# A change to a kernel

A Trainium2 kernel in Tile for eight cores. Each change is traced through the code before it is run; then its result is given, and at the end why.

## The inputs

From the reference program:

~~~python
kernel_name = 'mk_macaron_d1_jaxref_r8_f296b4'
~~~

The reference program's inputs, by name, type and shape, before any split over the cores:

~~~text
L0_attn_x: bfloat16 [4, 512, 128]
L0_attn_wq: bfloat16 [128, 16, 64]
L0_attn_bq: bfloat16 [16, 64]
L0_attn_wk: bfloat16 [128, 16, 64]
L0_attn_bk: bfloat16 [16, 64]
L0_attn_wv: bfloat16 [128, 16, 64]
L0_attn_bv: bfloat16 [16, 64]
L0_attn_wo: bfloat16 [16, 64, 128]
L0_attn_bo: bfloat16 [128]
L0_ffn_gate_w: bfloat16 [128, 8]
L0_ffn_gate_b: bfloat16 [8]
L0_ffn_w1: bfloat16 [8, 128, 512]
L0_ffn_b1: bfloat16 [8, 512]
L0_ffn_w2: bfloat16 [8, 512, 128]
L0_ffn_b2: bfloat16 [8, 128]
L0_ffn_ln_g: bfloat16 [128]
L0_ffn_ln_b: bfloat16 [128]
~~~

## The kernel

This version passes the check below.

~~~python
import concourse.bass as bass
from concourse import mybir
from concourse.libnrt import get_dma_mask_from_physical, logical_to_physical_core_id
AF = mybir.ActivationFunctionType
OP = mybir.AluOpType
BF = mybir.dt.bfloat16
F32 = mybir.dt.float32
ET = mybir.EngineType
EPS_LN = 1e-5
EPS_Z = 1e-6
TEMP = 0.9
NE = 8
def input_shard_spec():
    return {"L0_attn_x": ("core_a", ("core_b", "hbm"), None), "L0_attn_wo": (("core_b", "hbm"), None, None)}
def _route(arm, rank):
    lg = arm.logical
    node = arm.node_id_4
    me = logical_to_physical_core_id(lg, node, trn_type="TRN2")
    dst = logical_to_physical_core_id(lg - lg % 8 + rank, node, trn_type="TRN2")
    mask = get_dma_mask_from_physical(me, dst)
    return dict(pid=dst % 8, routing_id=arm.pa.rid, dma_engine_mask=mask), bin(mask).count("1")
def kernel(tc, ins, outs):
    nc = tc.nc
    V, S, G, T = nc.vector, nc.scalar, nc.gpsimd, nc.tensor
    out = outs[0]
    ins = {k: v[tuple(slice(None) for _ in v.shape)] for k, v in ins.items()}
    nosync = mybir.DependencyInfo(mybir.DependencyClass.NoSync, mybir.DependencyReason.DATA)
    def behind(i, after):
        tc.add_manual_dep(i.ins, after.ins.name, nosync, reason="issue order")
    with (
        tc.sbuf_pool(name="const", bufs=1) as cp,
        tc.sbuf_pool(name="work", bufs=4) as wp,
        tc.sbuf_pool(name="hid", bufs=8) as hp,
        tc.sbuf_pool(name="small", bufs=6) as sp,
        tc.psum_pool(name="big", bufs=4) as pbig,
        tc.psum_pool(name="py", bufs=2) as py,
        tc.psum_pool(name="pf", bufs=1) as pf,
        tc.psum_pool(name="pm", bufs=1) as pm,
    ):
        def row_bc(ap, n, p=128):
            return ap.rearrange("(o d) -> o d", o=1).to_broadcast([p, n])
        def ctile(shape, dt, name):
            return cp.tile(shape, dt, name=name)
        x0 = ctile([128, 2, 128], BF, "x0")
        w1s = ctile([128, NE, 512], BF, "w1s")
        w1 = ctile([128, NE, 512], BF, "w1")
        w2 = ctile([128, NE, 4, 128], BF, "w2")
        gwb = ctile([128, 8], BF, "gwb")
        gbt = ctile([128, 8], BF, "gbt")
        b2sb = ctile([8, 128], BF, "b2sb")
        lng_b = ctile([128, 128], BF, "lng_b")
        lnb_b = ctile([128, 128], BF, "lnb_b")
        bo_b = ctile([128, 128], BF, "bo_b")
        bq_r = ctile([64, 128], BF, "bq_r")
        mone = ctile([128, 1], F32, "mone")
        bkv = ctile([128, 512], BF, "bkv")
        wk = ctile([128, 1024], BF, "wk")
        wv = ctile([128, 1024], BF, "wv")
        wq = ctile([128, 1024], BF, "wq")
        wo = ctile([128, 2, 128], BF, "wo")
        wtile = ctile([128, 512], BF, "wtile")
        idf = ctile([128, 128], F32, "idf")
        idb = ctile([128, 128], BF, "idb")
        mt = ctile([128, 128], BF, "mt")
        mhalf = ctile([128, 1], F32, "mhalf")
        xn = ctile([128, 4, 128], F32, "xn")
        ones = ctile([128, 128], BF, "ones")
        dum = ctile([128, 1], F32, "dum")
        gw = ctile([128, 8], F32, "gw")
        gp = ctile([128, 128], F32, "gp")
        lnb_h = ctile([128, 128], F32, "lnb_h")
        ind = ctile([64, 4, 128], BF, "ind")
        selz = ctile([16, 8, 2, 64], BF, "selz")
        ksb = ctile([128, 2, 8, 16], BF, "ksb")
        kvp = ctile([128, 2, 4, 136], BF, "kvp")
        kvr = ctile([128, 2, 4, 136], BF, "kvr")
        w2s = ctile([128, 2, 2, 128], BF, "w2s")
        gath = nc.dram_tensor("gath", [2, 8, 128, 128], BF)[:, :, :, :]
        x1 = ctile([128, 2, 128], F32, "x1")
        x2 = ctile([128, 2, 128], F32, "x2")
        x1b = ctile([128, 2, 128], F32, "x1b")
        xo = ctile([128, 2, 128], BF, "xo")
        xaT = ctile([128, 2, 128], BF, "xaT")
        km = ctile([128, 2, 1024], BF, "km")
        vv = ctile([128, 2, 1024], BF, "vv")
        qm = ctile([128, 2, 8, 128], BF, "qm")
        qz = ctile([128, 2, 8, 128], BF, "qz")
        W2 = ctile([128, 2, 8, 128], BF, "W2")
        late = [G.memset(bkv[:], 1.0), G.memset(bq_r[:], 1.0)]
        V.memset(gbt[:], 0.0)
        P = nc.sync
        def ld_w1(e):
            P.dma_start(out=w1s[:, e:e + 2], in_=ins["L0_ffn_w1"][e:e + 2].rearrange("e d f -> d e f"))
        def ld_w2(e):
            P.dma_start(out=w2[:, e:e + 2], in_=ins["L0_ffn_w2"][e:e + 2].rearrange("e (p j) d -> p e j d", j=4))
        P.dma_start(out=x0[:], in_=ins["L0_attn_x"].rearrange("b p d -> p b d"))
        ld_w1(0)
        P.dma_start(out=gwb[:], in_=ins["L0_ffn_gate_w"])
        P.dma_start(out=w1[127:128], in_=ins["L0_ffn_b1"].rearrange("(o e) f -> o e f", o=1))
        ld_w1(2)
        P.dma_start(out=gbt[127:128], in_=ins["L0_ffn_gate_b"].rearrange("(o e) -> o e", o=1))
        ld_w1(4)
        ld_w2(0)
        ld_w1(6)
        ld_w2(2)
        ld_w2(4)
        P.dma_start(out=b2sb[:], in_=ins["L0_ffn_b2"])
        ld_w2(6)
        P.dma_start(out=lng_b[:], in_=row_bc(ins["L0_ffn_ln_g"], 128))
        P.dma_start(out=lnb_b[:], in_=row_bc(ins["L0_ffn_ln_b"], 128))
        P.dma_start(out=wk[:], in_=ins["L0_attn_wk"].rearrange("f h d -> f (h d)"))
        P.dma_start(out=bkv[0:33:32], in_=ins["L0_attn_bk"].rearrange("(a h) d -> a (h d)", a=2))
        P.dma_start(out=bkv[64:97:32], in_=ins["L0_attn_bv"].rearrange("(a h) d -> a (h d)", a=2))
        P.dma_start(out=wv[:], in_=ins["L0_attn_wv"].rearrange("f h d -> f (h d)"))
        P.dma_start(out=bo_b[:], in_=row_bc(ins["L0_attn_bo"], 128))
        P.dma_start(out=wq[:], in_=ins["L0_attn_wq"].rearrange("f h d -> f (h d)"))
        bq_f = ins["L0_attn_bq"].rearrange("(c t) d -> c (t d)", t=2)
        P.dma_start(out=bq_r[0:4, :], in_=bq_f[0:4])
        P.dma_start(out=bq_r[32:36, :], in_=bq_f[4:8])
        P.dma_start(out=wo[:], in_=ins["L0_attn_wo"].rearrange("(c t) m f -> (t m) c f", t=2))
        class Blk:
            pass
        last_pow = [None]
        def rstd(mv):
            ve = sp.tile([128, 1], F32, name="ve")
            V.tensor_scalar(ve[:], mv[:, 1:2], EPS_LN, None, op0=OP.add)
            r = sp.tile([128, 1], F32, name="rstd")
            last_pow[0] = G.tensor_tensor(r[:], ve[:], mhalf[:], op=OP.pow)
            return r
        def stats(xap):
            st = sp.tile([128, 6], F32, name="st")
            V.bn_stats(st[:], xap)
            mv = sp.tile([128, 2], F32, name="mv")
            V.bn_aggr(mv[:], st[:])
            return mv, rstd(mv)
        def prep(e, act):
            ps = pbig.tile([128, 512], F32, name="big")
            T.matmul(ps[:], mt[:], w1s[:, e, :], start=True, stop=True)
            if act:
                S.copy(w1[0:127, e], ps[0:127])
            else:
                V.tensor_copy(w1[0:127, e], ps[0:127])
        def normed(*a):
            run(normed_steps(*a))
        def normed_steps(k, i, xb, mv, r):
            V.tensor_scalar(xn[:, i, 0:127], xb[:, 0:127], mv[:, 0:1], r[:], op0=OP.subtract, op1=OP.mult)
            yield
            k.tp = pm.tile([128, 128], F32, name="m")
            T.transpose(k.tp[:], xn[:, i], idf[:])
            k.xT = wp.tile([128, 128], BF, name="xT")
            V.tensor_copy(k.xT[:], k.tp[:])
            yield
            k.xTf = wp.tile([128, 128], F32, name="xTf")
            S.copy(k.xTf[:], k.tp[:])
            yield
        def gates(k, pool, name):
            lg = pool.tile([128, 8], F32, name=name)
            T.matmul(lg[:], k.xTf[:], gw[:], start=True, stop=True)
            yield
            mx = sp.tile([128, 8], F32, name="mx")
            V.max(mx[:], lg[:])
            nb = sp.tile([128, 1], F32, name="nb")
            V.tensor_scalar(nb[:], mx[:, 0:1], mx[:, 1:2], -0.5 / TEMP, op0=OP.add, op1=OP.mult)
            kh = sp.tile([128, 8], F32, name="kh")
            V.tensor_scalar(kh[:], lg[:], mx[:, 1:2], 0.5, op0=OP.is_ge, op1=OP.mult)
            th = sp.tile([128, 8], F32, name="th")
            S.activation(th[:], lg[:], AF.Tanh, scale=1.0 / TEMP, bias=nb[:])
            yield
            k.p = sp.tile([128, 8], F32, name="p")
            V.scalar_tensor_tensor(k.p[:], th[:], 1.0, kh[:], op0=OP.add, op1=OP.mult)
            k.acc = wp.tile([128, 128], F32, name="acc")
            yield
        def up(k, e):
            k.h = getattr(k, "h", {})
            hps = pbig.tile([128, 4, 128], F32, name="big")
            for j in range(4):
                T.matmul(hps[:, j], w1[:, e, :].rearrange("d (p j) -> d j p", j=4)[:, j, :], k.xT[:], start=True, stop=True, skip_group_check=True)
            k.h[e] = hp.tile([128, 4, 128], BF, name="hT")
            return S.activation(k.h[e][:], hps[:], AF.Gelu)
        def dmm(k, e, big=False):
            y = pbig.tile([128, 128], F32, name="big") if big else py.tile([128, 128], F32, name="y")
            for j in range(4):
                T.matmul(y[:], k.h[e][:, j], w2[:, e, j], start=(j == 0), stop=(j == 3))
            return y
        def dacc(k, e, first, y, acc=None):
            acc = k.acc if acc is None else acc
            if first:
                V.tensor_scalar(acc[:], y[:], k.p[:, e:e + 1], None, op0=OP.mult)
            else:
                V.scalar_tensor_tensor(acc[:], y[:], k.p[:, e:e + 1], acc[:], op0=OP.mult, op1=OP.add)
        def down(k, e, first, big=False, acc=None):
            dacc(k, e, first, dmm(k, e, big), acc)
        def pT(k, pool=pm, name="m", act=False):
            ptp = pool.tile([8, 128], F32, name=name)
            T.transpose(ptp[:], k.p[:], idf[:])
            k.pT = sp.tile([8, 128], BF, name="pT")
            (S.copy if act else V.tensor_copy)(k.pT[:], ptp[:])
        def bmm(k):
            yb = pf.tile([128, 128], F32, name="f")
            T.matmul(yb[:], k.pT[:], b2sb[:], start=True, stop=True)
            return yb
        def bias2(acc, yb):
            V.tensor_tensor(acc[:], yb[:], acc[:], op=OP.add)
        def finish(k, xres, dst):
            xb2 = wp.tile([128, 128], F32, name="xb2")
            G.tensor_tensor(xb2[:], xres, lnb_h[:], op=OP.add)
            st = sp.tile([128, 6], F32, name="st")
            V.bn_stats(st[:], k.acc[:])
            yield
            mv = sp.tile([128, 2], F32, name="mv")
            V.bn_aggr(mv[:], st[:])
            yield
            r = rstd(mv)
            t = wp.tile([128, 128], F32, name="t")
            V.scalar_tensor_tensor(t[:], k.acc[:], mv[:, 0:1], gp[:], op0=OP.subtract, op1=OP.mult)
            yield
            V.scalar_tensor_tensor(dst, t[:], r[:], xb2[:], op0=OP.mult, op1=OP.add)
            yield
        def ln2(b):
            st = sp.tile([128, 6], F32, name="st")
            V.bn_stats(st[:], x1[:, b])
            G.tensor_tensor(x1b[:, b], x1[:, b], bo_b[:], op=OP.add)
            yield
            mv = sp.tile([128, 2], F32, name="mv")
            V.bn_aggr(mv[:], st[:])
            yield
            r = rstd(mv)
            yield
            xnb = wp.tile([128, 128], BF, name="xnb")
            V.tensor_scalar(xnb[:], x1[:, b], mv[:, 0:1], r[:], op0=OP.subtract, op1=OP.mult)
            yield
            tp = pm.tile([128, 128], BF, name="m")
            T.transpose(tp[:], xnb[:], idb[:])
            yield
            V.tensor_copy(xaT[:, b], tp[:])
            yield
        def chain1(k, b):
            yield from finish(k, x0[:, b], x1[:, b])
            yield from ln2(b)
        def exps(ps):
            e = wp.tile([128, 512], BF, name="e")
            S.activation(e[:], ps, AF.Exp, bias=mone[:])
            return e
        def phi(dst, ps, e):
            V.scalar_tensor_tensor(dst, e[:], 1.0, ps, op0=OP.min, op1=OP.max)
        def kvbias(gs):
            pss = []
            for g in gs:
                ps = pbig.tile([128, 512], F32, name="big")
                pss.append(ps)
                n = 2 if g < 2 else 1
                T.matmul(ps[:], ones[32 * g:32 * g + n, :], bkv[32 * g:32 * g + n, :], start=True, stop=False, tile_position=(32 * g, 0), skip_group_check=True)
            return pss
        def kvmain(b, gs, pss):
            for ps, g in zip(pss, gs):
                h = slice((g % 2) * 512, (g % 2) * 512 + 512)
                T.matmul(ps[:], xaT[:, b], (wk, wv)[g // 2][:, h], start=False, stop=True, skip_group_check=True)
        def qbias(hs):
            pss = []
            for h in hs:
                ps = pbig.tile([128, 4, 128], F32, name="big")
                pss.append(ps)
                T.matmul(ps[:], bq_r[32 * h:32 * h + 5, :], ind[32 * h:32 * h + 5], start=True, stop=False, tile_position=(32 * h, 0), skip_group_check=True)
            return pss
        def qmain(b, hs, pss):
            for h, ps in zip(hs, pss):
                for c in range(4 * h, 4 * h + 4):
                    T.matmul(ps[:, c % 4], wq[:, c * 128:(c + 1) * 128], xaT[:, b], start=False, stop=True, skip_group_check=True)
            return [ps[:].rearrange("p c t -> p (c t)") for ps in pss]
        def qhalf(b, h):
            return qmain(b, (h,), qbias((h,)))[0]
        def qdst(b, h):
            return qm[:, b, 4 * h:4 * h + 4].rearrange("p c t -> p (c t)")
        def half(h):
            return slice(512 * h, 512 * h + 512)
        def kvacc(b):
            for h in range(2):
                kvps = pbig.tile([128, 4, 64], F32, name="big") if b else py.tile([128, 4, 64], F32, name="y")
                for c in range(4 * h, 4 * h + 4):
                    for t in range(2):
                        s = slice(c * 128 + 64 * t, c * 128 + 64 * t + 64)
                        T.matmul(kvps[64 * t:64 * t + 64, c % 4], vv[:, b, s], km[:, b, s], start=True, stop=True, tile_position=(0, 64 * t), skip_group_check=True)
                S.copy(kvp[:, b, 2 * h:2 * h + 2, 0:128], kvps[:].rearrange("p (q c) d -> p q (c d)", q=2))
                yield
            ksp = pm.tile([128, 8], F32, name="m")
            for c in range(8):
                T.matmul(ksp[:, c:c + 1], km[:, b, c * 128:(c + 1) * 128], ones[:, 0:1], start=True, stop=True, skip_group_check=True)
            V.tensor_copy(kvp[:, b, :, 128:136], ksp[:].unsqueeze(1).to_broadcast([128, 4, 8]))
            yield
        def kvsend(cc, b):
            for arm in tc.SwitchCoreId([ET.Pool], n=256):
                rank = arm.logical % 8
                tot = 0
                for d in (1, 2, 3, 0):
                    q = (rank + d) % 4
                    rt, n = _route(arm, rank // 4 * 4 + q)
                    tot += n
                    cc.remote_dma(kvr[:, b, rank % 4], kvp[:, b, q], remote_sem=cc.sems[b], **rt)
                cc.wait_inc(cc.sems[b], tot, acquire=[kvr[:, b]])
        def ksums(b):
            for t in range(2):
                r = slice(64 * t, 64 * t + 64)
                with nc.allow_low_precision("bf16 matmul operand"):
                    V.tensor_reduce(ksb[r, b].rearrange("p c h -> p (c h)")[:, t:127 + t:18], kvr[r, b, :, 128:136].rearrange("p s c -> p c s"), axis=mybir.AxisListType.X, op=OP.add)
        def w2mm(b):
            w2p = py.tile([128, 2, 128], F32, name="y")
            for c in range(2):
                for s in range(4):
                    for t in range(2):
                        r = slice(64 * t, 64 * t + 64)
                        T.matmul(w2p[r, c], kvr[r, b, s, 64 * c:64 * c + 64], wo[r, c], start=(s == 0), stop=(s == 3), tile_position=(64 * t, 64 * t), skip_group_check=True)
            S.copy(w2s[:, b], w2p[:])
        def w2send(cc, b):
            for arm in tc.SwitchCoreId([ET.Pool], n=256):
                rank = arm.logical % 8
                tot = 0
                for d in (1, 2, 3, 0):
                    rt, n = _route(arm, rank // 4 * 4 + (rank + d) % 4)
                    tot += n
                    cc.remote_dma(W2[:, b, 2 * (rank % 4):2 * (rank % 4) + 2], w2s[:, b], remote_sem=cc.sems[4 + b], **rt)
                cc.wait_inc(cc.sems[4 + b], tot, acquire=[W2[:, b]])
        def zfac(b):
            den = pf.tile([128, 16], F32, name="f")
            for c in range(8):
                T.matmul(den[:], qm[:, b, c], ksb[:, b, c], start=(c == 0), stop=(c == 7))
            yield
            de = sp.tile([128, 16], F32, name="de")
            V.tensor_scalar(de[:], den[:], EPS_Z, None, op0=OP.add)
            z = sp.tile([128, 16], F32, name="z")
            V.reciprocal(z[:], de[:])
            zp = pf.tile([16, 128], F32, name="f")
            T.transpose(zp[:], z[:], idf[:])
            yield
            zT = sp.tile([16, 128], BF, name="zT")
            V.tensor_copy(zT[:], zp[:])
            yield
            zrs = []
            for h in range(2):
                zr = py.tile([128, 4, 128], F32, name="y") if b == 0 else pf.tile([128, 4, 128], F32, name="f") if h == 0 else pm.tile([128, 4, 128], F32, name="m")
                for c in range(4 * h, 4 * h + 4):
                    T.matmul(zr[:, c % 4], selz[:, c].rearrange("p t d -> p (t d)"), zT[:], start=True, stop=True, skip_group_check=True)
                zrs.append(zr)
            yield
            for h in range(2):
                V.tensor_tensor(qz[:, b, 4 * h:4 * h + 4], qm[:, b, 4 * h:4 * h + 4], zrs[h][:], op=OP.mult)
                yield
        def attn_mm(b):
            at = py.tile([128, 128], F32, name="y")
            for c in range(8):
                T.matmul(at[:], qz[:, b, c], W2[:, b, c], start=(c == 0), stop=(c == 7))
            return at
        def attn_add(b, at):
            V.tensor_tensor(x2[:, b], at[:], x1b[:, b], op=OP.add)
        def run(g):
            for _ in g:
                pass
        def fill(n, pool=None):
            ps = pm.tile([128, 512], F32, name="m") if pool == "m" else pf.tile([128, 512], F32, name="f")
            for _ in range(n):
                T.matmul(ps[:], wtile[:, 0:128], wtile[:], start=True, stop=True, skip_group_check=True)
        def step(g, n=1):
            for _ in range(n):
                next(g, None)
        with tc.manual_schedule(engines={ET.DVE, ET.Activation, ET.PE}):
            V.memset(idf[:], 0.0)
            i0 = G.affine_select(out=idf[:], in_=idf[:], pattern=[[-1, 128]], compare_op=OP.not_equal, fill=1.0, base=0, channel_multiplier=1)
            V.memset(wtile[:], 0.0)
            V.memset(dum[:], 0.0)
            S.activation(dum[:], dum[:], AF.Gelu)
            V.memset(mhalf[:], -0.5)
            V.memset(xn[:, :, 127:128], 1.0)
            V.memset(ones[:], 1.0)
            V.memset(mone[:], -1.0)
            V.tensor_copy(idb[:], idf[:])
            i1 = G.affine_select(out=mt[:], in_=idb[:], pattern=[[0, 128]], compare_op=OP.not_equal, fill=-1.0, base=-127, channel_multiplier=1)
            G.memset(mt[:, 127:128], 0.0)
            with tc.collective(replica_groups=[list(range(8))], shared_outs=[kvr[:], W2[:], gath[:]], sems=6) as cc:
                fill(6)
                kA, kB = Blk(), Blk()
                mA, rA = stats(x0[:, 0])
                mB, rB = stats(x0[:, 1])
                for m in late:
                    behind(m, last_pow[0])
                behind(G.memset(selz[:], 1.0), last_pow[0])
                G.affine_select(out=selz[:], in_=selz[:], pattern=[[-2, 8], [-1, 2], [0, 64]], compare_op=OP.is_equal, fill=0.0, base=0, channel_multiplier=1)
                behind(G.memset(ksb[:], 0.0), last_pow[0])
                behind(G.memset(ind[:], 1.0), last_pow[0])
                for g in (0, 32):
                    G.affine_select(out=ind[g:g + 4], in_=ind[g:g + 4], pattern=[[-1, 4], [0, 128]], compare_op=OP.is_equal, fill=0.0, base=0, channel_multiplier=1)
                prep(0, True)
                prep(1, True)
                normed(kA, 0, x0[:, 0], mA, rA)
                gps = pf.tile([128, 8], F32, name="f")
                T.matmul(gps[:], mt[:], gwb[:], start=True, stop=False)
                T.matmul(gps[:], idb[96:128], gbt[96:128], start=False, stop=True, tile_position=(96, 0))
                V.tensor_copy(gw[:], gps[:])
                nB = normed_steps(kB, 1, x0[:, 1], mB, rB)
                step(nB)
                prep(2, False)
                up(kA, 0)
                step(nB)
                gA, gB = gates(kA, pf, "f"), gates(kB, pm, "m")
                step(gA)
                up(kA, 1)
                step(gA)
                step(nB)
                up(kA, 2)
                prep(3, False)
                up(kB, 0)
                run(gA)
                prep(4, False)
                down(kA, 0, True)
                up(kA, 3)
                prep(5, True)
                down(kA, 1, False)
                up(kA, 4)
                prep(6, False)
                down(kA, 2, False)
                pT(kA)
                up(kA, 5)
                prep(7, True)
                down(kA, 3, False)
                up(kA, 6)
                bias2(kA.acc, bmm(kA))
                down(kA, 4, False)
                up(kA, 7)
                step(gB)
                V.tensor_scalar(gp[:], lng_b[:], 0.5, None, op0=OP.mult)
                down(kA, 5, False)
                up(kB, 1)
                step(gB)
                down(kA, 6, False)
                chA, chB = chain1(kA, 0), chain1(kB, 1)
                run(gB)
                up(kB, 2)
                V.tensor_scalar(lnb_h[:], lnb_b[:], 0.5, None, op0=OP.mult)
                down(kA, 7, False)
                pT(kB)
                step(chA, 3)
                up(kB, 3)
                down(kB, 0, True)
                b1 = wp.tile([128, 128], F32, name="acc1")
                up(kB, 4)
                down(kB, 1, True, False, b1)
                step(chA)
                up(kB, 5)
                down(kB, 2, False)
                step(chA)
                up(kB, 6)
                down(kB, 3, False, False, b1)
                step(chA, 2)
                down(kB, 4, False)
                up(kB, 7)
                down(kB, 5, False, False, b1)
                step(chA)
                ybB = bmm(kB)
                down(kB, 6, False)
                kvA = kvbias((0, 1, 2, 3))
                step(chA)
                bias2(b1, ybB)
                step(chA)
                down(kB, 7, False, False, b1)
                V.tensor_tensor(kB.acc[:], kB.acc[:], b1[:], op=OP.add)
                kvmain(0, (0, 1, 2, 3), kvA)
                step(chB)
                eka = [exps(kvA[h][:]) for h in range(2)]
                for h in range(2):
                    S.copy(vv[:, 0, half(h)], kvA[2 + h][:])
                step(chB)
                phi(km[:, 0, half(0)], kvA[0][:], eka[0])
                step(chB)
                fill(3)
                phi(km[:, 0, half(1)], kvA[1][:], eka[1])
                step(chB)
                qa = [qhalf(0, 0)]
                ac = kvacc(0)
                step(ac, 2)
                step(chB, 3)
                step(ac)
                kvsend(cc, 0)
                qa.append(qhalf(0, 1))
                eqa = [exps(q) for q in qa]
                fill(2)
                step(chB)
                phi(qdst(0, 0), qa[0], eqa[0])
                step(chB)
                kb = kvbias((0, 1))
                w2mm(0)
                w2send(cc, 0)
                step(chB)
                kvmain(1, (0, 1), kb)
                ekb = [exps(kb[h][:]) for h in range(2)]
                vb = kvbias((2,))
                ksums(0)
                phi(qdst(0, 1), qa[1], eqa[1])
                zA = zfac(0)
                step(zA)
                kvmain(1, (2,), vb)
                S.copy(vv[:, 1, half(0)], vb[0][:])
                step(zA)
                fill(1, "m")
                phi(km[:, 1, half(0)], kb[0][:], ekb[0])
                vb = kvbias((3,))
                step(zA, 2)
                phi(km[:, 1, half(1)], kb[1][:], ekb[1])
                qb = qbias((0, 1))
                kvmain(1, (3,), vb)
                S.copy(vv[:, 1, half(1)], vb[0][:])
                qb = qmain(1, (0, 1), qb)
                eqb = [exps(q) for q in qb]
                step(zA, 2)
                attn_add(0, attn_mm(0))
                kA, kB = Blk(), Blk()
                st = sp.tile([128, 6], F32, name="st")
                V.bn_stats(st[:], x2[:, 0])
                ac = kvacc(1)
                step(ac, 2)
                S.activation(dum[:], dum[:], AF.Gelu)
                mA = sp.tile([128, 2], F32, name="mv")
                V.bn_aggr(mA[:], st[:])
                step(ac)
                rA = rstd(mA)
                kvsend(cc, 1)
                fill(4)
                phi(qdst(1, 0), qb[0], eqb[0])
                nA = normed_steps(kA, 2, x2[:, 0], mA, rA)
                step(nA)
                phi(qdst(1, 1), qb[1], eqb[1])
                ksums(1)
                run(nA)
                zB = zfac(1)
                step(zB)
                w2mm(1)
                w2send(cc, 1)
                gA, gB = gates(kA, pbig, "big"), gates(kB, pm, "m")
                fA, fB = finish(kA, x2[:, 0], xo[:, 0]), finish(kB, x2[:, 1], xo[:, 1])
                def store(b):
                    for arm in tc.SwitchCoreId([ET.Pool], n=256):
                        rank = arm.logical % 8
                        rt, n = _route(arm, 0)
                        cc.remote_dma(gath[b, rank], xo[:, b], remote_sem=cc.sems[2 + b], **rt)
                        if b == 1 and rank == 0:
                            tot = 0
                            me = logical_to_physical_core_id(arm.logical, arm.node_id_4, trn_type="TRN2")
                            for s in range(8):
                                src = logical_to_physical_core_id(arm.logical + s, arm.node_id_4, trn_type="TRN2")
                                tot += bin(get_dma_mask_from_physical(src, me)).count("1")
                            for i in range(2):
                                cc.wait_inc(cc.sems[2 + i], tot, acquire=[gath[i]])
                up(kA, 0)
                step(zB)
                up(kA, 1)
                step(gA)
                step(zB, 2)
                step(gA)
                up(kA, 2)
                step(zB)
                y0 = dmm(kA, 0)
                up(kA, 3)
                step(gA)
                step(zB)
                up(kA, 4)
                dacc(kA, 0, True, y0)
                up(kA, 5)
                attn_add(1, attn_mm(1))
                st = sp.tile([128, 6], F32, name="st")
                V.bn_stats(st[:], x2[:, 1])
                mB = sp.tile([128, 2], F32, name="mv")
                V.bn_aggr(mB[:], st[:])
                rB = rstd(mB)
                pT(kA, pbig, "big")
                a1 = wp.tile([128, 128], F32, name="acc1")
                down(kA, 1, True, False, a1)
                up(kA, 6)
                y2 = dmm(kA, 2)
                up(kA, 7)
                y3 = dmm(kA, 3, True)
                ybA = bmm(kA)
                y4 = dmm(kA, 4)
                dacc(kA, 2, False, y2)
                nB = normed_steps(kB, 3, x2[:, 1], mB, rB)
                step(nB)
                dacc(kA, 3, False, y3, a1)
                dacc(kA, 4, False, y4)
                run(nB)
                down(kA, 5, False, False, a1)
                y6 = dmm(kA, 6, True)
                up(kB, 0)
                dacc(kA, 6, False, y6)
                bias2(a1, ybA)
                step(gB)
                up(kB, 1)
                step(gB)
                down(kA, 7, False, False, a1)
                up(kB, 2)
                y0 = dmm(kB, 0)
                run(gB)
                V.tensor_tensor(kA.acc[:], kA.acc[:], a1[:], op=OP.add)
                step(fA)
                up(kB, 3)
                dacc(kB, 0, True, y0)
                step(fA)
                up(kB, 4)
                a1 = wp.tile([128, 128], F32, name="acc1")
                down(kB, 1, True, False, a1)
                step(fA)
                pT(kB)
                up(kB, 5)
                down(kB, 2, False)
                up(kB, 6)
                down(kB, 3, False, False, a1)
                step(fA)
                store(0)
                up(kB, 7)
                down(kB, 4, False)
                down(kB, 5, False, True, a1)
                ybB = bmm(kB)
                down(kB, 6, False, True)
                bias2(a1, ybB)
                down(kB, 7, False, True, a1)
                V.tensor_tensor(kB.acc[:], kB.acc[:], a1[:], op=OP.add)
                run(fB)
                store(1)
        for arm in tc.SwitchCoreId([ET.SP, ET.Activation], n=256):
            if arm.logical % 8 == 0:
                o = out.rearrange("(a b) s d -> b a s d", b=2)
                for b in range(2):
                    (nc.scalar, nc.sync)[b].dma_start(out=o[b], in_=gath[b].rearrange("(a q) p d -> a (q p) d", a=2))
~~~

## The check

Each version is built for the chip and then run in the instruction-level simulator with its race detector on. The run must end, and the outputs must be finite and agree with the reference within bounds. A version can fail by a data race, a semaphore race, a deadlock, NaN or inf, wrong values, a read of memory that it has not written, or a refusal by the build. The simulator fills memory that was never written with NaN and refuses most reads of bytes that still belong to an earlier tile. Tile gives a tile its slot at its first write; tiles of one tag take their slots in the order in which the code first writes them, while other ready work may be reordered; a deadlock over slots is found when the kernel is built.

## Change 1, to the kernel above

~~~diff
--- before.py
+++ after.py
@@ -122,10 +122,8 @@
             pass
         last_pow = [None]
         def rstd(mv):
-            ve = sp.tile([128, 1], F32, name="ve")
-            V.tensor_scalar(ve[:], mv[:, 1:2], EPS_LN, None, op0=OP.add)
             r = sp.tile([128, 1], F32, name="rstd")
-            last_pow[0] = G.tensor_tensor(r[:], ve[:], mhalf[:], op=OP.pow)
+            last_pow[0] = G.tensor_scalar(r[:], mv[:, 1:2], EPS_LN, -0.5, op0=OP.add, op1=OP.pow)
             return r
         def stats(xap):
             st = sp.tile([128, 6], F32, name="st")
~~~

### Trace

1. The diff has one hunk, in `rstd(mv)`. It removes the tile `ve` (pool `small`, bufs=6, tag `ve`, [128,1] F32) and the Vector add of `EPS_LN`. It replaces the GpSimd `tensor_tensor(r, ve, mhalf, op=OP.pow)` by one GpSimd `tensor_scalar(r, mv[:, 1:2], EPS_LN, -0.5, op0=OP.add, op1=OP.pow)`. `mhalf` stays allocated and memset but loses its reader. No PSUM bank, semaphore or shared buffer is touched.

2. Arithmetic. Before: ve = var + 1e-5, then r = ve ** mhalf with `V.memset(mhalf[:], -0.5)`. After: (var + 1e-5) ** -0.5, with op0 applied first and then op1 on its result. The order of operands in pow is base = stream, exponent = scalar, matching in0 ** in1. Elsewhere `V.tensor_scalar(xn..., mv[:, 0:1], r[:], op0=OP.subtract, op1=OP.mult)` uses the same stream-first convention: (x − mean)·r. Values agree to fp32 rounding; var ≥ 0, so the base is at least 1e-5 and no NaN arises from a negative base.

3. Operand legality. `mv` is `sp.tile([128, 2], F32)`, in SBUF, and `r` is in SBUF, so the rule that GpSimd cannot access PSUM is met. `mv[:, 1:2]` starts at a 4-byte offset inside an fp32 tile, element-aligned. Partition count is 128 on both sides. The immediates are fp32 scalars. Is pow through `tensor_scalar` on GpSimd accepted? The passing code already issues `OP.pow` on GpSimd as a tensor-tensor op, so the ALU operation exists on that engine. The Trainium skill does not say which two-op forms GpSimd takes; no printed line or rule refuses add followed by pow. This stays a small residual risk.

4. Who writes `mv[:, 1:2]` before the read? In `stats`, `V.bn_aggr(mv[:], st[:])` writes both columns, then `rstd(mv)` follows. In `finish` and `ln2`, `V.bn_aggr(mv[:], st[:])` comes before a `yield` and then `r = rstd(mv)`. For `mA` and `mB` of the second layer, `V.bn_aggr` precedes `rstd` directly. Every call has its writer first, and Tile records the cross-engine read after write, so GpSimd waits on Vector.

5. Slot life of `mv`. The GpSimd read now also has to finish before a `mv` slot is reused. Tag `mv` has 6 slots: in order mA, mB, finish A, ln2 A, finish B, ln2 B, then layer-two mA (the seventh, slot of the first mA). The first mA's readers are `rstd` and the `xn` tensor_scalar in `normed`, both issued long before. The GpSimd accessor becomes part of the release dependencies, since releases depend on all accessors. Could it wait on something behind the seventh `bn_aggr`? That pow needs only the first `bn_aggr`, and `xn` needs its result before everything else, so no cycle forms. The later mB is eighth and the fB and fA instances follow: ninth is fA's, reusing the third slot, whose chain finished at `x1[:, 0]`; tenth is fB's, reusing the slot of ln2 A. All are closed.

6. Manual ordering. `behind(m, last_pow[0])` uses `after.ins.name` of the returned object. `last_pow[0]` now holds the return of `G.tensor_scalar`. Other code uses returned objects of `G.memset` and `G.tensor_tensor` the same way; `.ins` is needed. Engine instruction builders return such a handle, as `i.ins` on memset shows. The edge is still GpSimd to GpSimd, NoSync. Does the pow wait for one of the late memsets? `late` writes `bkv` and `bq_r`; pow reads `mv`, from `x0` through `bn_stats`. No dependence leads back, so the order is acyclic.

7. Manual schedule. DVE, Activation and PE keep written order inside `tc.manual_schedule`. Removing one Vector instruction per `rstd` shortens that order only. Does a Vector wait vanish that ordered something else? The add fed only `ve`, read only by the pow; its dependency is now carried directly from `bn_aggr`. In `finish`, the next Vector instruction `t` reads `mv` itself, concurrent reading with GpSimd, which conflicts with nothing.

8. GpSimd cores. `mv[:, 1:2]` and `r` cover the same 128 partitions, each core on its own 16, and the writer is Vector, guarded by Tile's semaphore. `mhalf` is written and never read; no rule on dead writes appears, and `mhalf` is a const with bufs=1 so nothing waits for its slot.

9. Hang rule: the new instruction is on GpSimd and not on Vector, so the two-SBUF-input hang does not reach it; it has a single tensor input. Dropping the Vector add removes no explicit wait.

10. Weighing: the formula is unchanged, the inputs are written before the read, slots and edges remain acyclic. The riskiest access is the GpSimd read of `mv[:, 1:2]`, closed by `V.bn_aggr(mv[:], st[:])` ahead of every `rstd`. The only open point is acceptance of the add-then-pow form on GpSimd. A pass is forecast, with a refusal by the build next.

Verdict before the run: it passes the check (chance of passing: 88 in 100).

### Result

The version was refused by the build.

~~~text
AssertionError: tensor_scalar on nc.gpsimd: op0=add and op1=pow must each be one of bypass, add, subtract, mult, max, min, is_equal, is_gt, is_ge, is_le, is_lt, the Pool engine's TENSOR_SCALAR op set (neuron-cc: NCC_IXCG966 "Instruction engine check failed (Pool)"; a bit-vector op pair is a Vector-engine-only form there, NCC_IBIR766). not_equal and the bit-vector ops run on nc.vector.tensor_scalar; divide, pow, mod and abs_max on neither engine's tensor_scalar
~~~

## Trying a fix

The build stops at the one new line of `rstd`: `G.tensor_scalar` with op0=add and op1=pow. Both must come from the listed op set of Pool's TENSOR_SCALAR; `add` is in it, `pow` is not, and the message rules pow out on Vector's tensor_scalar as well. Step 3 left this form open because `OP.pow` already ran as a GpSimd `tensor_tensor`, but that is another instruction with its own op set. A repair must return pow to `tensor_tensor` with exponent tile `mhalf`, and keep the epsilon add off Vector. A GpSimd `tensor_scalar` with add alone is in the set and can write `r`; pow then works in place, so tile `ve` stays gone. `last_pow` must hold the second instruction. No other line uses `OP.pow`.

~~~diff
--- before.py
+++ after.py
@@ -124,5 +124,6 @@
         def rstd(mv):
             r = sp.tile([128, 1], F32, name="rstd")
-            last_pow[0] = G.tensor_scalar(r[:], mv[:, 1:2], EPS_LN, -0.5, op0=OP.add, op1=OP.pow)
+            G.tensor_scalar(r[:], mv[:, 1:2], EPS_LN, None, op0=OP.add)
+            last_pow[0] = G.tensor_tensor(r[:], r[:], mhalf[:], op=OP.pow)
             return r
         def stats(xap):
~~~

The add is in the listed set, and pow keeps the instruction kind that passed before. The values are those of the passing kernel. New is a GpSimd pair on `r`, the second in place: Tile orders it after the first, both cover the same 128 partitions, and readers of `r` wait for the pow. The tag `rstd` keeps its six slots, and no PSUM or remote count changes. The remaining risk is a changed Pool order around the switch arms, which is small. Chance of passing: 93 in 100.

The patched version passed the check.

The pass confirms that GpSimd takes `tensor_scalar` with add alone and the in-place pow on `r`; the patched version was not run on a chip. The patch cures the fault for the check. It keeps the tile `ve` and the Vector add out, but gives up the fusion into one instruction: each `rstd` now issues two GpSimd instructions. The build required only that pow leave `tensor_scalar`; keeping the epsilon add off Vector serves the aim of the change, and the add on Vector passed in the kernel before it.

## Why change 1 failed

The rule that decides the case comes from the build's message: an operation has to be in the set of the instruction that carries it, on the engine that issues it. Before the change the instruction form protected these lines: `G.tensor_tensor(r[:], ve[:], mhalf[:], op=OP.pow)` took its exponent from a second tensor, and the epsilon was added by a separate `V.tensor_scalar`.

On a chip. The build refuses this version, so no program exists and nothing reaches a chip.

The trace in hindsight. Step 3 met the deciding place and let it go: "so the ALU operation exists on that engine" and "no printed line or rule refuses add followed by pow". It assumed that an operation accepted in one instruction form is accepted in another, and then rested on the absence of a rule. Step 10 repeats the point as "The only open point" and still forecasts a pass.

The printed code gave a warning, though not proof. Its only use of `OP.pow` is the two-tensor form, fed by a constant tile `mhalf` filled with -0.5, and every `tensor_scalar` call of the kernel before the change stands on Vector. A constant tile kept only to supply an exponent suggested that the immediate form might be unavailable. The patched version reads that tile again.

Step 4 has a small slip: it says that `V.bn_aggr` precedes `rstd` directly for the second layer's `mA` and `mB`, but for `mA` a `step(ac)` stands between them. This is harmless, since the writer still comes first. The slot counts in step 5 hold, and the formula in step 2 is algebraically the same.

To carry over. When a change moves an operation into another instruction form or onto another engine, as here `pow` from `tensor_tensor` into `tensor_scalar`, check the operation set of that instruction on that engine; acceptance in one form does not carry over to another.
